# A change to a kernel

A Trainium2 kernel in raw Bass. Each change is traced through the code before it is run; then its result is given, and at the end why.

## The inputs

From the reference program:

~~~python
kernel_name = 'mk_audio_tower_d1_tok_audfeat1024_r4_ddba73'
~~~

The reference program's inputs, by name, type and shape:

~~~text
x: float32 [16, 256, 128]
L0_tok_W: float32 [256, 640]
L0_tok_b: float32 [256]
L0_tok_gamma: float32 [256]
L0_tok_beta: float32 [256]
L0_tok_running_mean: float32 [256]
L0_tok_running_var: float32 [256]
L0_attn_Wq: float32 [256, 256]
L0_attn_Wk: float32 [256, 256]
L0_attn_Wv: float32 [256, 256]
L0_attn_Wo: float32 [256, 256]
L0_attn_bo: float32 [256]
L0_attn_rel_emb: float32 [32, 16]
L0_ffn_w_gate: float32 [768, 256]
L0_ffn_w_up: float32 [768, 256]
L0_ffn_w_down: float32 [256, 768]
~~~

## The kernel

This version passes the check below. Parts that the changes do not touch are left out, as marked.

~~~python
import itertools
import math
from contextlib import ExitStack
import numpy as np
import concourse.bass as bass
from concourse import mybir
F32, F16, BF16 = mybir.dt.float32, mybir.dt.float16, mybir.dt.bfloat16
I16, U16, I32 = mybir.dt.int16, mybir.dt.uint16, mybir.dt.int32
ALU = mybir.AluOpType
ACT = mybir.ActivationFunctionType
X = mybir.AxisListType.X
ABSMAX = bass.bass_isa.ReduceOp.absmax
B, T, D = 16, 256, 128
CTX = 5
N = T - CTX + 1
TT = N // 2
C = 256
H, DH = 16, 16
KT = C // 128
NP = 256
G = 4
# ... lines 22 to 43 left out
def audio_tower(nc, x, cw, cb, gamma, beta, rmean, rvar, wq, wk, wv, wo, bo, rel, wg, wu, wd, hot, eyes, out):
    with ExitStack() as ctx:
# ... lines 46 to 52 left out
        res = nc.dram_tensor("res", (B, TT, 2 * C), F32)
        up_raw = nc.dram_tensor("up_raw", (CH, 2, 128, UW), F32)
        identf = sb("identf", [128, 128])
        x2t = sb("x2t", [128, B, KT, N])
# ... lines 57 to 61 left out
        amax_x = sb("amax_x", [128, B])
        names = """nhalf_set ff_in0 ff_in1 ff_in2 biasN_in cw_in w_loaded wspread ff_in ffT_ps ff_hi ff_lo consts wamax wall wpow winv_s wdq_s wdq_i wdq_w wT_ps wT_hi wT_lo wabs lines_ps lines_sb
            lines_dram bias_in flipT_ps biasT_r vec_ready rstd_ps cbx_r vec_in ident anti_in var_in pool_init dve_init act_init
            x_in xT_ps xh_r xl_r conv_ps relu_r v1_r h_r hb_r bns_r mv_r ve_r rstd_r nb_r xn_r
            xnT_ps xnh_r xnl_r q_ps k_ps v_ps qh_r ql_r kh_r kl_r va_r stack_in
            p1_ps mx_r mT_ps mneg_r mneg_in p2_ps sb_r exp_r pv_ps osb_r oT_ps rc_r on_r onT_ps onh_r onl_r
            wo_ps h2_r spilled bns2_r mv2_r ve2_r rstd2_r nb2_r nm2_r nm_r xn2_r x2T_ps x2_r ax_r
# ... lines 69 to 73 left out
        def wait(eng, name, count):
            if isinstance(count, int) and count <= 0:
                return
            eng.wait_ge(S[name], count)
# ... lines 78 to 101 left out
        va = [sba(f"va{i}", [128, 2, H, 32]) for i in range(2)]
        qh, ql, kh, kl = (sba(n, [128, 2, NP], F16) for n in ("qh", "ql", "kh", "kl"))
        mneg = sba("mneg", [H, NP], F16)
# ... lines 105 to 112 left out
        xh, xl = sba("xh", [128, T], F16), sba("xl", [128, T], F16)
        h = sba("h", [128, 2, C])
        hall = sba("hall", [128, B, 2 * C])
        bns, bns2 = sba("bns", [128, 2, 6]), sba("bns2", [128, 2, 6])
        mv, mv2 = sba("mv", [128, 2, 2]), sba("mv2", [128, 2, 2])
        ve, ve2 = sba("ve", [128, 2]), sba("ve2", [128, 2])
        rstd, rstd2 = sba("rstd", [128, 2]), sba("rstd2", [128, 2])
        nb, nb2 = sba("nb", [128, 2]), sba("nb2", [128, 2])
        xn, xn2 = sba("xn", [128, 2, C]), sba("xn2", [128, 2, C])
        xnh, xnl = sba("xnh", [128, KT, N], F16), sba("xnl", [128, KT, N], F16)
# ... lines 123 to 125 left out
        osb = sba("osb", [128, G, N])
        rc = sba("rc", [128, 2, H])
        on = sba("on", [128, 2, C])
        onh, onl = sba("onh", [128, KT, N], F16), sba("onl", [128, KT, N], F16)
        x2_f = x2t[:].rearrange("p b k n -> p (b k n)")
        hall_f = hall[:].rearrange("p b n -> p (b n)")
        xn2_f, on_f = (v[:].rearrange("p t c -> p (t c)") for v in (xn2, on))
        pt_f = pt[:].rearrange("p a b n -> p (a b n)")
        sbr_f = sbr[:].rearrange("p a n -> p (a n)")
        osb_f = osb[:].rearrange("p g n -> p (g n)")
# ... lines 136 to 146 left out
        sq_dram = [wq, wk, wv, wo]
# ... lines 148 to 269 left out
        def dve_first(dve):
            nc.vector.memset(nhalf[:], -0.5).then_inc(S["nhalf_set"], 1)
            nc.vector.memset(epsc[:], EPS).then_inc(S["nhalf_set"], 1)
            nc.vector.memset(minus[:], -1.0).then_inc(S["nhalf_set"], 1)
            nc.vector.memset(lt_s[:, 0:TT - 1], MASKED).then_inc(S["lines_sb"], 1)
            nc.vector.memset(ln_s[:, N:LINE], MASKED).then_inc(S["lines_sb"], 1)
            for t in kS:
                nc.vector.memset(t[:].rearrange("p h n -> p (h n)").bitcast(F32), TWO_ONES
                                 ).then_inc(S["dve_init"], 1)
            for t in (qh, ql, kh, kl):
                nc.vector.memset(t[:, :, N:NP], 0.0).then_inc(S["dve_init"], 1)
            nc.vector.memset(mneg[:, N:NP], 0.0).then_inc(S["dve_init"], 1)
            dve.wait_ge(S["lines_ps"], 2)
            nc.vector.tensor_copy(lt_s[:, TT - 1:LINE], ps[0:H, 0, TT - 1:LINE]).then_inc(S["lines_sb"], 1)
            nc.vector.tensor_copy(ln_s[:, 0:N], ps[0:H, 1, 0:N]).then_inc(S["lines_sb"], 1)
            dve.wait_ge(S["cw_in"], 16)
            nc.vector.tensor_reduce(wam[:, 0:1], cw_n.rearrange("p a b -> p (a b)"), X, ALU.max,
                                    apply_absolute_value=True).then_inc(S["wamax"], 1)
            dve_step(dve, -3, 1)
            power(dve, 0, 1, 1, 4, 256)
            dve.wait_ge(S["winv_s"], 1)
            for j in range(len(banks)):
                lo_of(dve, j)
            dve.wait_ge(S["w_loaded"], 64)
            for i in range(4):
                nc.vector.tensor_reduce(wam[:, 1 + i:2 + i], sq_n[:, i].rearrange("p a b -> p (a b)"), X,
                                        ALU.max, apply_absolute_value=True).then_inc(S["wamax"], 1)
            dve.wait_ge(S["vec_in"], 80)
            dve.wait_ge(S["rstd_ps"], 1)
            nc.vector.tensor_tensor(bc[:, 1, :].rearrange("p (j k) -> p j k", k=KT),
                                    bc[:, 1, :].rearrange("p (j k) -> p j k", k=KT),
                                    ps[:, 0, 0:C].rearrange("p (k j) -> p j k", k=KT), ALU.mult
                                    ).then_inc(S["vec_ready"], 1)
            dve.wait_ge(S["vec_ready"], 3)
            nc.vector.tensor_tensor(shift, shift, bc[:, 1, :], ALU.mult).then_inc(S["vec_ready"], 1)
            dve.wait_ge(S["vec_ready"], 4)
            nc.vector.tensor_tensor(bc[:, 2, :], bc[:, 2, :], shift, ALU.subtract).then_inc(S["vec_ready"], 1)
            dve.wait_ge(S["anti_in"], 16)
            nc.vector.tensor_copy(antib[0:TT], anti[0:TT]).then_inc(S["dve_init"], 1)
            power(dve, 1, 5, 2, 5, 0)
            dve.wait_ge(S["winv_s"], 2)
            nc.vector.tensor_scalar(qks[:, 0:1], wscale[:, W_Q:W_Q + 1], DH ** -0.5, None, ALU.mult
                                    ).then_inc(S["dve_init"], 1)
            nc.vector.tensor_copy(qks[:, 1:2], wscale[:, W_K:W_K + 1]).then_inc(S["dve_init"], 1)
            for t in va:
                nc.vector.memset(t[:, :, :, DH:32], 1.0).then_inc(S["dve_init"], 1)
            lo_of(dve, len(banks))
            lo_of(dve, len(banks) + 1)
        def act_first(act):
            act.dma_start(identf[:], eyes[:, 0:128]).then_inc(S["ident"], 16)
            act.dma_start(anti, eyes[:, 128:128 + TT]).then_inc(S["anti_in"], 16)
            act.dma_start(var, rvar.rearrange("(p k) -> p k", p=128)).then_inc(S["var_in"], 16)
            for i, v in enumerate(vec_dram):
                dst = bc[:, i, :] if i < 4 else shift
                act.dma_start(dst, bcast(v)).then_inc(S["vec_in"], 16)
            act_step(act, -3, 1)
            act.wait_ge(S["winv_s"], 1)
            for j in range(len(banks)):
                hi_of(act, j)
            act.wait_ge(S["winv_s"], 2)
            for j in range(2):
                hi_of(act, len(banks) + j)
        def pe_first(pe):
            pe.wait_ge(S["consts"], 32)
            for i in range(2):
                nc.tensor.matmul(ps[0:H, i, 0:LINE], rel_s, hot_s[:, i * LINE:(i + 1) * LINE],
                                 start=True, stop=True).then_inc(S["lines_ps"], 1)
            pe.wait_ge(S["ident"], 16)
            pe.wait_ge(S["cw_in"], 16)
            for j, group in enumerate(banks):
                for n, g in enumerate(group):
                    last = nc.tensor.transpose(ps[:, 2 + j, n * 128:(n + 1) * 128], g[0], identf[:])
                last.then_inc(S["wT_ps"], 1)
            pe_step(pe, -3, 1)
            spread(pe, 0, 1, 4, 256)
            pe.wait_ge(S["vec_ready"], 2)
            pe.wait_ge(S["lines_sb"], 4)
            for k in range(KT):
                last = nc.tensor.transpose(ps[:, 0, k * 128:(k + 1) * 128], var[:, k:k + 1].broadcast_to([128, 128]),
                                           identf[:])
            last.then_inc(S["rstd_ps"], 1)
            spread(pe, 1, 5, 5, 0)
        OB, MB = 4, 6
# ... lines 353 to 383 stand in the diff
        def step_order(engine, b):
            order, extra = ORDERS[engine]
            if not isinstance(b, int):
                return order
            todo = []
            for st in order:
                if runs(b, st[1]):
# ... lines 391 to 401 stand in the diff
            return not isinstance(b, int) or 0 <= b + off < B
        def misc_free(pe, stage, b):
            if stage not in misc_at:
                return
            r, i = misc_at[stage]
            i -= 1
            for back in range(5):
                while i >= 0:
                    _, name, per, n, off = MISC[r][i]
                    if runs(b - back if isinstance(b, int) else b, off):
                        return wait(pe, name, per * (b - back + off) + n)
                    i -= 1
                i += len(MISC[r])
        def score_free(pe, st, b):
            i = PIECES.index(st) - 4
            for back in range(5):
                while i >= 0:
                    kind, off, n = PIECES[i]
                    if runs(b - back if isinstance(b, int) else b, off):
                        return wait(pe, "sb_r" if kind == "P2" else "mx_r", 12 * (b - back + off) + n + 1)
                    i -= 4
                i += len(PIECES)
        def piece_heads(n):
            g, j = n // 3, n % 3
            if j == 2:
                return range(4 * g, 4 * g + 4), TT
            return range(4 * g + 2 * j, 4 * g + 2 * j + 2), N
        def three(out_ap, pairs):
            todo = []
            for (ah, al), (bh, bl) in pairs:
                todo += [(ah, bh), (al, bh), (ah, bl)]
            for i, (a, w) in enumerate(todo):
                last = nc.tensor.matmul(out_ap, a, w, start=(i == 0), stop=(i == len(todo) - 1))
            return last
        def pe_step(pe, b, par):
            odd = 1 - par
            for st in step_order("pe", b):
                name, off = st[0], st[1]
                part = st[2] if len(st) > 2 else 0
                c = b + off
                if name in misc_bank:
                    bank = ps[:, misc_bank[name], :]
                if name == "ffT":
                    wait(pe, "wdq_w", 1)
                    wait(pe, "sb_r", 12 * B)
                    for n, g in enumerate(ff_banks[part]):
                        last = nc.tensor.transpose(ps[:, FF_BANK[part], n * 128:(n + 1) * 128], g[0], identf[:])
                    last.then_inc(S["ffT_ps"], 1)
                elif name == "ffspread":
                    wait(pe, "sb_r", 12 * B)
                    spread(pe, 5, 6, 3, 0)
                elif name == "flip":
                    pe.wait_ge(S["bias_in"], 16)
                    pe.wait_ge(S["anti_in"], 16)
                    wait(pe, "biasT_r", part - 1)
                    nc.tensor.matmul(ps[0:TT, OB + part % 2, 0:2 * N], anti[0:TT], flipT[0:TT, 2 * part:2 * part + 2],
                                     start=True, stop=True).then_inc(S["flipT_ps"], 1)
                elif name == "xT":
                    wait(pe, "x_in", 16 * (c + 1))
                    misc_free(pe, name, b)
                    nc.tensor.transpose(bank[:, 0:128], xin[:, 0], identf[:])
                    nc.tensor.transpose(bank[:, 128:256], xin[:, 1], identf[:]).then_inc(S["xT_ps"], 1)
                elif name == "conv":
                    if part == 0:
                        if isinstance(c, int) and c == 0:
                            wait(pe, "wT_lo", LO_CONV)
                        wait(pe, "xh_r", c + 1)
                        wait(pe, "xl_r", c + 1)
                        misc_free(pe, name, b)
                    t = part // 3
                    products = []
                    for i in range(CTX):
                        rows = slice(t * TT + i, t * TT + i + TT)
                        products += [(xh[:, rows], wcT[:, 0, i, :]), (xl[:, rows], wcT[:, 0, i, :]),
                                     (xh[:, rows], wcT[:, 1, i, :])]
                    for i in range(part % 3 * 5, part % 3 * 5 + 5):
                        last = nc.tensor.matmul(bank[0:TT, t * C:(t + 1) * C], *products[i], start=(i == 0),
                                                stop=False)
                    if part % 3 == 2:
                        if isinstance(c, int) and c == 0:
                            wait(pe, "cbx_r", CBX)
                        last = nc.tensor.matmul(bank[0:TT, t * C:(t + 1) * C], ones[:], cbx[:], start=False, stop=True)
                    if part == 5:
                        last.then_inc(S["conv_ps"], 1)
                elif name == "xnT":
                    wait(pe, "xn_r", 2 * (c + 1))
                    misc_free(pe, name, b)
                    for k in range(KT):
                        for t in range(2):
                            last = nc.tensor.transpose(bank[:, k * N + t * TT:k * N + (t + 1) * TT],
                                                       xn[0:TT, t, k * 128:(k + 1) * 128], identf[0:TT, 0:TT])
                    last.then_inc(S["xnT_ps"], 1)
                elif name in ("q", "k"):
                    w = wqT if name == "q" else wkT
                    if part == 0:
                        if isinstance(c, int) and c == 0:
                            wait(pe, "wT_lo", LO_Q if name == "q" else LO_K)
                        wait(pe, "xnh_r", c + 1)
                        wait(pe, "xnl_r", c + 1)
                        misc_free(pe, name, b)
                    cols = slice(part * 128, (part + 1) * 128)
                    todo = [(w[:, 0, k, cols], xnh[:, k]) for k in range(KT)]
                    todo += [(w[:, 0, k, cols], xnl[:, k]) for k in range(KT)]
                    todo += [(w[:, 1, k, cols], xnh[:, k]) for k in range(KT)]
                    for i, (a, v) in enumerate(todo):
                        last = nc.tensor.matmul(bank[:, part * N:(part + 1) * N], a, v, start=(i == 0),
                                                stop=(i == 5))
                    if part == 1:
                        last.then_inc(S[name + "_ps"], 1)
                elif name == "v":
                    if part == 0:
                        if isinstance(c, int) and c == 0:
                            wait(pe, "wT_lo", LO_V)
                        misc_free(pe, name, b)
                    rows = slice(part * TT, (part + 1) * TT)
                    last = three(bank[0:TT, part * C:(part + 1) * C],
                                 [((xnh[:, k, rows], xnl[:, k, rows]), (wvT[:, 0, k], wvT[:, 1, k]))
                                  for k in range(KT)])
                    if part == 1:
                        last.then_inc(S["v_ps"], 1)
                elif name == "P1":
                    if part == 0:
                        if isinstance(c, int) and c == 0:
                            wait(pe, "dve_init", INIT)
                            wait(pe, "biasN_in", 16)
                        wait(pe, "stack_in", 96 * (c + 1))
                    score_free(pe, st, b)
                    heads, w = piece_heads(part)
                    qt = slice(0, TT) if w == TT else slice(TT, N)
                    dst = ps[0:TT, score_bank[name, part], 0:2 * N]
                    nc.tensor.matmul(dst, antib[0:TT], biasN[0:TT, heads[0]:heads[-1] + 1, N - w:N],
                                     start=True, stop=True)
                    for n, hd in enumerate(heads):
                        last = nc.tensor.matmul(dst[:, n * w:(n + 1) * w], qS[odd][0:P1_ROWS, hd, qt],
                                                kS[odd][0:P1_ROWS, hd, 0:w], start=False, stop=True,
                                                skip_group_check=True)
                    last.then_inc(S["p1_ps"], 1)
                elif name == "mT":
                    wait(pe, "mx_r", 12 * (c + 1))
                    misc_free(pe, name, b)
                    for t in range(2):
                        last = nc.tensor.matmul(bank[0:H, t * TT:(t + 1) * TT], mx[0:TT, t, :], identf[0:TT, 0:TT],
                                                start=True, stop=True)
                    last.then_inc(S["mT_ps"], 1)
                elif name == "P2":
                    if part == 0:
                        wait(pe, "mneg_in", 16 * (c + 1))
                    score_free(pe, st, b)
                    heads, w = piece_heads(part)
                    kt = slice(TT, N) if w == TT else slice(0, TT)
                    for n, hd in enumerate(heads):
                        last = nc.tensor.matmul(ps[0:TT, score_bank[name, part], n * w:(n + 1) * w],
                                                kS[par][0:P2_ROWS, hd, kt], qS[par][0:P2_ROWS, hd, N - w:N],
                                                start=True, stop=True)
                    last.then_inc(S["p2_ps"], 1)
                elif name == "PV":
                    g, vc = part, va[odd if off else par]
# ... lines 559 to 567 stand in the diff
                        nc.tensor.matmul(ps[32 * i:32 * i + 32, OB + g % 2, 0:N], vc[0:TT, 0, 4 * g + i, :],
                                         p[:, i // 2, (i % 2) * N:(i % 2) * N + N], start=True, stop=True,
                                         skip_group_check=True)
                    for i in range(4):
                        last = nc.tensor.matmul(ps[32 * i:32 * i + 32, OB + g % 2, TT:N],
                                                vc[0:TT, 1, 4 * g + i, :], p[:, 2, i * TT:(i + 1) * TT],
                                                start=False, stop=True, skip_group_check=True)
                    last.then_inc(S["pv_ps"], 1)
                elif name in ("OT0", "OT1"):
                    t = int(name[2])
                    wait(pe, "osb_r", 4 * (c + 1))
                    misc_free(pe, name, b)
                    for g in range(G):
                        last = nc.tensor.transpose(bank[0:TT, g * 128:(g + 1) * 128],
                                                   osb[:, g, t * TT:(t + 1) * TT], identf[:])
                    last.then_inc(S["oT_ps"], 1)
                elif name == "onT":
                    wait(pe, "on_r", 2 * (c + 1))
                    misc_free(pe, name, b)
                    for k in range(KT):
                        for t in range(2):
                            last = nc.tensor.transpose(bank[:, k * N + t * TT:k * N + (t + 1) * TT],
                                                       on[0:TT, t, k * 128:(k + 1) * 128], identf[0:TT, 0:TT])
                    last.then_inc(S["onT_ps"], 1)
                elif name == "wo":
                    if part == 0:
                        if isinstance(c, int) and c == 0:
                            wait(pe, "wT_lo", LO_O)
                        wait(pe, "onh_r", c + 1)
                        wait(pe, "onl_r", c + 1)
                        misc_free(pe, name, b)
                    rows = slice(part * TT, (part + 1) * TT)
                    last = three(bank[0:TT, part * C:(part + 1) * C],
                                 [((onh[:, k, rows], onl[:, k, rows]), (woT[:, 0, k], woT[:, 1, k]))
                                  for k in range(KT)])
                    if part == 1:
                        last.then_inc(S["wo_ps"], 1)
                elif name == "x2T":
                    wait(pe, "xn2_r", 2 * (c + 1))
                    misc_free(pe, name, b)
                    for k in range(KT):
                        for t in range(2):
                            last = nc.tensor.transpose(bank[:, k * N + t * TT:k * N + (t + 1) * TT],
                                                       xn2[0:TT, t, k * 128:(k + 1) * 128], identf[0:TT, 0:TT])
                    last.then_inc(S["x2T_ps"], 1)
        def misc(stage):
            return ps[:, misc_bank[stage], :]
        def whole(ap):
            return ap[:].rearrange("p k n -> p (k n)")
        def hall_of(c):
            return hall[0:TT, c, :] if isinstance(c, int) else hall[0:TT, bass.ds(c, 1), :].rearrange("p a n -> p (a n)")
        def x2t_of(c):
            return x2t[:, c] if isinstance(c, int) else x2t[:, bass.ds(c, 1)].rearrange("p a k n -> p (a k) n")
        def ff_largest(dve, i):
            dve.wait_ge(S[f"ff_in{i}"], 16)
            nc.vector.tensor_reduce(ff_s[i], ff_n[i].rearrange("p (a b) -> p a b", b=BLOCK), X, ALU.max,
                                    apply_absolute_value=True).then_inc(S["wabs"], 1)
            dve.wait_ge(S["wabs"], i + 1)
            nc.vector.tensor_reduce(wam[:, 5 + i:6 + i], ff_s[i], X, ALU.max).then_inc(S["wamax"], 1)
            dve.wait_ge(S["wamax"], 6 + i)
            nc.vector.tensor_scalar(ff_s[i], ff_s[i], 1.0 / WQMAX, FLOOR, ALU.mult, ALU.max).then_inc(S["wdq_s"], 1)
            dve.wait_ge(S["wdq_s"], 2 * i + 1)
            nc.vector.reciprocal(ff_r[i], ff_s[i]).then_inc(S["wdq_s"], 1)
        def ff_integers(dve, i):
            v, vi = (t[i].rearrange("p (a b) -> p a b", b=BLOCK) for t in (ff_n, ff_i))
            dve.wait_ge(S["wdq_s"], 2 * i + 2)
            nc.vector.tensor_tensor(vi, v, ff_r[i].unsqueeze(2).broadcast_to([128, NB, BLOCK]), ALU.mult
                                    ).then_inc(S["wdq_i"], 1)
        def ff_values(dve, i):
            v, vi = (t[i].rearrange("p (a b) -> p a b", b=BLOCK) for t in (ff_n, ff_i))
            dve.wait_ge(S["wdq_i"], i + 1)
            nc.vector.tensor_tensor(v, vi, ff_s[i].unsqueeze(2).broadcast_to([128, NB, BLOCK]), ALU.mult
                                    ).then_inc(S["wdq_w"], 1)
        def dve_step(dve, b, par):
            for st in step_order("dve", b):
                name, off = st[0], st[1]
                c = b + off
                if name == "ffabs":
                    ff_largest(dve, 0)
                elif name == "ffint":
                    ff_integers(dve, 0)
                elif name == "ffval":
                    ff_values(dve, 0)
                elif name == "ffpow":
# ... lines 652 to 654 left out
                elif name == "fflo":
# ... lines 656 to 660 left out
                elif name == "P2":
# ... lines 662 to 670 left out
                elif name == "P1":
# ... lines 672 to 679 left out
                elif name == "xl":
                    wait(dve, "xh_r", c + 1)
                    wait(dve, "conv_ps", c)
                    nc.vector.tensor_tensor(xl[:], misc("xT")[:, 0:T], xh[:], ALU.subtract).then_inc(S["xl_r"], 1)
                elif name in ("stats", "stats2"):
                    if name == "stats":
                        src, m, s6, sfx, ready = h, mv, bns, "", "h_r"
                    else:
                        src, m, s6, sfx, ready = hall_of(c).rearrange("p (t c) -> p t c", t=2), mv2, bns2, "2", "h2_r"
# ... lines 689 to 698 left out
                elif name == "xnl":
                    wait(dve, "xnh_r", c + 1)
                    wait(dve, "v_ps", c)
                    nc.vector.tensor_tensor(whole(xnl), misc("xnT")[:, 0:2 * N], whole(xnh), ALU.subtract
                                            ).then_inc(S["xnl_r"], 1)
                elif name in ("ql", "kl"):
                    hi, lo, col = (qh, ql, 0) if name == "ql" else (kh, kl, 1)
# ... lines 706 to 710 left out
                elif name == "on":
# ... lines 712 to 717 left out
                    nc.vector.tensor_tensor(on[0:TT, t].rearrange("p (h e) -> p h e", e=DH), src[:, :, 0:DH],
                                            rc[0:TT, t].unsqueeze(2).broadcast_to([TT, H, DH]), ALU.mult
                                            ).then_inc(S["on_r"], 1)
                elif name == "onl":
                    wait(dve, "onh_r", c + 1)
                    wait(dve, "wo_ps", c)
                    nc.vector.tensor_tensor(whole(onl), misc("onT")[:, 0:2 * N], whole(onh), ALU.subtract
                                            ).then_inc(S["onl_r"], 1)
                elif name == "h2":
                    wait(dve, "wo_ps", c + 1)
                    wait(dve, "hb_r", c + 1)
                    nc.vector.scalar_tensor_tensor(hall_of(c), misc("wo")[0:TT], wscale[0:TT, W_O:W_O + 1], hall_of(c),
                                                   ALU.mult, ALU.add).then_inc(S["h2_r"], 1)
                elif name == "ax":
                    wait(dve, "x2_r", c + 1)
# ... lines 733 to 735 left out
        def act_step(act, b, par):
            odd = 1 - par
            for st in step_order("act", b):
                name, off = st[0], st[1]
                c = b + off
                if name == "ffhi":
# ... lines 742 to 745 left out
                                         scale=winv[:, group[0][4]:group[0][4] + 1]).then_inc(S["ff_hi"], 1)
                elif name == "P2":
                    n = st[2]
                    wait(act, "sb_r", 12 * c + n + 1)
                    wait(act, "pv_ps", 4 * c + n // 3 - 1)
                    nc.scalar.activation(pt[0:TT, n // 3 % 2, n % 3], sbr[0:TT, n % 4], ACT.Exp
                                         ).then_inc(S["exp_r"], 1)
                elif name == "whi":
                    hi_of(act, len(banks) + st[2])
                elif name == "flipT":
                    i = st[2]
                    act.wait_ge(S["flipT_ps"], i + 1)
                    nc.scalar.activation(biasT[0:TT, 2 * i:2 * i + 2].rearrange("p h n -> p (h n)"),
                                         ps[0:TT, OB + i % 2, 0:2 * N], ACT.Copy).then_inc(S["biasT_r"], 1)
                elif name == "osb":
                    g = st[2]
                    wait(act, "pv_ps", 4 * c + g + 1)
                    if g == 0:
                        wait(act, "oT_ps", 2 * c)
                    nc.scalar.activation(osb[:, g], ps[:, OB + g % 2, 0:N], ACT.Copy).then_inc(S["osb_r"], 1)
                elif name == "xh":
                    wait(act, "xT_ps", c + 1)
                    wait(act, "conv_ps", c)
                    nc.scalar.activation(xh[:], misc("xT")[:, 0:T], ACT.Copy).then_inc(S["xh_r"], 1)
                elif name == "relu":
                    wait(act, "conv_ps", c + 1)
                    wait(act, "xn_r", 2 * c)
                    wait(act, "hb_r", c)
                    nc.scalar.activation(h[0:TT], misc("conv")[0:TT].rearrange("p (t c) -> p t c", t=2), ACT.Relu,
                                         scale=wscale[0:TT, 0:1]).then_inc(S["relu_r"], 1)
                elif name in ("xn", "xn2"):
                    if name == "xn":
                        src, dst, r, o, sfx, read = h, xn, rstd, nb, "", "xnT_ps"
                    else:
                        src, dst, r, o, sfx, read = (hall_of(c).rearrange("p (t c) -> p t c", t=2), xn2, rstd2, nb2, "2",
                                                     "x2T_ps")
                    wait(act, f"nb{sfx}_r", c + 1)
                    wait(act, read, c)
                    for t in range(2):
                        nc.scalar.activation(dst[0:TT, t], src[0:TT, t], ACT.Identity, bias=o[0:TT, t:t + 1],
                                             scale=r[0:TT, t:t + 1]).then_inc(S[f"xn{sfx}_r"], 1)
                elif name == "mneg":
                    wait(act, "mT_ps", c + 1)
                    wait(act, "mneg_in", 16 * c)
                    nc.scalar.activation(mneg[:, 0:N], misc("mT")[0:H, 0:N], ACT.Copy, scale=-1.0
                                         ).then_inc(S["mneg_r"], 1)
                elif name == "xnh":
                    wait(act, "xnT_ps", c + 1)
                    wait(act, "v_ps", c)
                    nc.scalar.activation(whole(xnh), misc("xnT")[:, 0:2 * N], ACT.Copy).then_inc(S["xnh_r"], 1)
                elif name in ("qh", "kh"):
                    hi, col = (qh, 0) if name == "qh" else (kh, 1)
                    if isinstance(c, int) and c == 0:
                        wait(act, "dve_init", INIT)
                    wait(act, name[0] + "_ps", c + 1)
                    wait(act, "stack_in", 96 * c)
                    nc.scalar.activation(hi[:, :, 0:N], misc(name[0])[:, 0:2 * N].rearrange("p (m n) -> p m n", m=2),
                                         ACT.Copy, scale=qks[:, col:col + 1]).then_inc(S[name + "_r"], 1)
                elif name == "va":
                    wait(act, "v_ps", c + 1)
                    wait(act, "pv_ps", 4 * (c - 1))
                    nc.scalar.activation(va[odd][0:TT, :, :, 0:DH],
                                         misc("v")[0:TT].rearrange("p (t h e) -> p t h e", t=2, h=H), ACT.Copy,
                                         scale=wscale[0:TT, W_V:W_V + 1]).then_inc(S["va_r"], 1)
                elif name == "onh":
                    wait(act, "onT_ps", c + 1)
                    wait(act, "wo_ps", c)
                    nc.scalar.activation(whole(onh), misc("onT")[:, 0:2 * N], ACT.Copy).then_inc(S["onh_r"], 1)
                elif name == "x2":
                    wait(act, "x2T_ps", c + 1)
                    nc.scalar.activation(x2t_of(c), misc("x2T")[:, 0:2 * N].rearrange("p (k n) -> p k n", k=KT),
                                         ACT.Copy).then_inc(S["x2_r"], 1)
        def pool_norm(pool, c, m, v, r, o, sfx):
            wait(pool, f"mv{sfx}_r", 2 * (c + 1))
            wait(pool, f"xn{sfx}_r", 2 * c)
            nc.gpsimd.tensor_tensor(v[0:TT], m[0:TT, :, 1], epsc[0:TT], ALU.add).then_inc(S[f"ve{sfx}_r"], 1)
            nc.gpsimd.tensor_tensor(o[0:TT], m[0:TT, :, 0], minus[0:TT], ALU.mult).then_inc(S[f"nm{sfx}_r"], 1)
            wait(pool, f"ve{sfx}_r", c + 1)
            nc.gpsimd.tensor_tensor(r[0:TT], v[0:TT], nhalf[0:TT], ALU.pow).then_inc(S[f"rstd{sfx}_r"], 1)
            wait(pool, f"rstd{sfx}_r", c + 1)
            wait(pool, f"nm{sfx}_r", c + 1)
            nc.gpsimd.tensor_tensor(o[0:TT], o[0:TT], r[0:TT], ALU.mult).then_inc(S[f"nb{sfx}_r"], 1)
        def pool_step(pool, b, par):
            if runs(b, -1):
                pool_norm(pool, b - 1, mv2, ve2, rstd2, nb2, "2")
            if runs(b, 2):
                c = b + 2
                wait(pool, "relu_r", c + 1)
                nc.gpsimd.tensor_tensor(h[0:TT], h[0:TT], bc[0:TT, 1:2, :].broadcast_to([TT, 2, C]), ALU.mult
                                        ).then_inc(S["v1_r"], 1)
                wait(pool, "v1_r", c + 1)
                nc.gpsimd.tensor_tensor(h[0:TT], h[0:TT], bc[0:TT, 2:3, :].broadcast_to([TT, 2, C]), ALU.add
                                        ).then_inc(S["h_r"], 1)
            if runs(b, 2):
                pool_norm(pool, c, mv, ve, rstd, nb, "")
                wait(pool, "h_r", c + 1)
                hc = hall_of(c).rearrange("p (t c) -> p t c", t=2)
                nc.gpsimd.tensor_tensor(hc, h[0:TT], bc[0:TT, 3:4, :].broadcast_to([TT, 2, C]), ALU.add
                                        ).then_inc(S["hb_r"], 1)
        def load_x(sp, c):
            unregistered(sp, c)
            wait(sp, "xT_ps", c)
            src = x[c] if isinstance(c, int) else x[bass.ds(c, 1)].rearrange("a t d -> (a t) d")
            sp.dma_start(xin[:], src.rearrange("(a p) d -> p a d", p=128)).then_inc(S["x_in"], 16)
        def sp_step(sp, b, par):
            odd = 1 - par
            if runs(b, 0):
                unregistered(sp, b)
                wait(sp, "mneg_r", b + 1)
                sp.dma_start(qS[par][P1_ROWS:P2_ROWS], mneg[:]).then_inc(S["mneg_in"], 16)
            if isinstance(b, int) and b == B - 1:
                wait(sp, "p1_ps", 12 * B)
                wait(sp, "conv_ps", B)
                sp.dma_start(ff_view(0), ff_dram[0]).then_inc(S["ff_in0"], 16)
            if runs(b, 1):
                c = b + 1
                if isinstance(c, int) and c == 0:
                    wait(sp, "pool_init", 2)
                    wait(sp, "dve_init", INIT)
                for nm, dst, parts in (("q", qS[odd], ((qh, (0, 2)), (ql, (1,)))),
                                       ("k", kS[odd], ((kh, (0, 1)), (kl, (2,))))):
                    done = valued(sp, 12 * (c - 1))
                    for (src, rows), ready in zip(parts, ("h_r", "l_r")):
                        wait(sp, nm + ready, c + 1)
                        if ready == "h_r":
                            wait(sp, "p2_ps", done)
                        for i in rows:
                            sp.dma_start(dst[16 * i:16 * i + DH], src[:]).then_inc(S["stack_in"], 16)
            if runs(b, 3):
                load_x(sp, b + 3)
            if runs(b, -1):
                c = b - 1
                unregistered(sp, c)
                wait(sp, "h2_r", c + 1)
                if isinstance(c, int):
                    sp.dma_start(res.ap()[c], hall[0:TT, c, :]).then_inc(S["spilled"], 16)
                else:
                    sp.dma_start(res.ap()[bass.ds(c, 1)].rearrange("a p n -> (a p) n"),
                                 hall[0:TT, bass.ds(c, 1), :].rearrange("p a n -> p (a n)")).then_inc(S["spilled"], 16)
        INIT = 2 + 2 + 4 + 1 + 1 + 2
        with nc.Block() as block:
            @block.tensor
            def _(pe):
                pe_first(pe)
                for b in range(-2, 2):
                    pe_step(pe, b, b % 2)
                with pe.Fori(1, 6) as k:
                    for par in range(2):
                        pe_step(pe, 2 * k + par, par)
                for b in range(12, 17):
                    pe_step(pe, b, b % 2)
            @block.vector
            def _(dve):
                dve_first(dve)
                for b in range(-2, 2):
                    dve_step(dve, b, b % 2)
                with dve.Fori(1, 6) as k:
                    for par in range(2):
                        dve_step(dve, 2 * k + par, par)
                for b in range(12, 17):
                    dve_step(dve, b, b % 2)
            @block.scalar
            def _(act):
                act_first(act)
                for b in range(-2, 2):
                    act_step(act, b, b % 2)
                with act.Fori(1, 6) as k:
                    for par in range(2):
                        act_step(act, 2 * k + par, par)
                for b in range(12, 17):
                    act_step(act, b, b % 2)
            @block.gpsimd
            def _(pool):
                pool_first(pool)
                for b in range(-2, 2):
                    pool_step(pool, b, b % 2)
                with pool.Fori(1, 6) as k:
                    for par in range(2):
                        pool_step(pool, 2 * k + par, par)
                for b in range(12, 17):
                    pool_step(pool, b, b % 2)
            @block.sync
            def _(sp):
# ... lines 929 to 936 left out
                sp.wait_ge(S["spilled"], 16 * B)
# ... lines 938 to 941 left out
        scalars = """ax pax ag pag au pau ap pap ao pao t least_g least_u least_p least_o
# ... lines 943 to 961 left out
        SPREAD = ["ax", "ag", "au", "ap", "ao"]
# ... lines 963 to 1053 left out
        with nc.Block() as block:
            @block.vector
            def _(dve):
                nc.vector.tensor_reduce(col["ax"], amax_x[:], X, ALU.max).then_inc(S["ared"], 1)
                gathered(dve, "ax")
# ... lines 1059 to 1184 left out
            def _(pe):
                over_partitions(pe, "ax")
# ... lines 1187 to 1339 left out
def kernel(x, L0_tok_W, L0_tok_b, L0_tok_gamma, L0_tok_beta, L0_tok_running_mean, L0_tok_running_var, L0_attn_Wq,
# ... lines 1341 to 1345 left out
    given = dict(x=x, cw=L0_tok_W, cb=L0_tok_b, gamma=L0_tok_gamma, beta=L0_tok_beta, rmean=L0_tok_running_mean,
                 rvar=L0_tok_running_var, wq=L0_attn_Wq, wk=L0_attn_Wk, wv=L0_attn_Wv, wo=L0_attn_Wo, bo=L0_attn_bo,
# ... lines 1348 to 1352 left out
    out = nc.dram_tensor("out", (B, N, C), F32, kind="ExternalOutput").ap()
# ... lines 1354 to 1356 left out
~~~

## The check

Each version is built for the chip and then run in the instruction-level simulator with its race detector on. The run must end, and the outputs must be finite and agree with the reference within bounds. A version can fail by a data race, a semaphore race, a deadlock, NaN or inf, wrong values, a read of memory that it has not written, or a refusal by the build. The simulator fills memory that was never written with NaN and refuses most reads of bytes that still belong to an earlier tile. The race detector takes semaphore waits and drains, with what follows from them, as order. Queue order serves between TensorE's matmuls and transposes, except in the row-tile case below; on another engine it does not order a compute instruction's write after an earlier compute instruction's read, whatever the distance. It also counts as data races, when nothing orders them, two engines on one PSUM bank and 32-partition quadrant, reads included; two matmuls from different row tiles of one tiling mode into one bank and quadrant; and two Pool instructions in which different Q7 cores both read or both write the same 16 partitions, the cores being counted from each operand's start partition. A wait on an engine's compute instruction covers its earlier compute instructions. Most reads of SBUF or PSUM bytes last written under another tensor's name are refused, padding included.

## Change 1, to the kernel above

~~~diff
--- before.py
+++ after.py
@@ -353,31 +353,31 @@
         def pieces(kind, off, first, end):
             return [(kind, off, n) for n in range(first, end)]
         P2, P1 = pieces("P2", 0, 0, 12), pieces("P1", 1, 0, 12)
-        PE_ORDER = [("mT", 0, 0), ("q", 1, 0), ("q", 1, 1), ("k", 1, 0), ("k", 1, 1)] + P2[0:4] + [
-                    ("conv", 2, 0), P2[4], ("conv", 2, 1), ("x2T", -1, 0), P2[5], ("conv", 2, 2), P2[6], ("PV", 0, 0),
+        PE_ORDER = [("mT", 0, 0), ("OT0", -1, 0), ("OT1", -1, 0), ("q", 1, 0), ("q", 1, 1), ("k", 1, 0), ("k", 1, 1)
+                    ] + P2[0:3] + [("onT", -1, 0), P2[3], ("conv", 2, 0), P2[4], ("conv", 2, 1), ("wo", -1, 0),
+                    ("wo", -1, 1), P2[5], ("conv", 2, 2), P2[6], ("PV", 0, 0),
                     ("conv", 2, 3), P2[7], ("conv", 2, 4), P2[8], ("conv", 2, 5), P2[9], ("PV", 0, 1), P2[10], P2[11],
-                    ("v", 1, 0), P1[0], ("v", 1, 1), P1[1], ("PV", 0, 2), P1[2], P1[3], ("xT", 3, 0), P1[4],
-                    ("PV", 0, 3), P1[5], P1[6], ("OT0", 0, 0), ("OT1", 0, 0), P1[7], P1[8], ("onT", 0, 0), P1[9],
-                    P1[10], ("xnT", 2, 0), P1[11], ("wo", 0, 0), ("wo", 0, 1)]
-        DVE_ORDER = [("h2", -1), ("stats2", -1), ("ql", 1), ("kl", 1), ("ax", -2)] + P2 + P1[0:4] + [
-                     ("stats", 2), P1[4], ("xl", 3), P1[5], ("on", 0, 0), P1[6], ("on", 0, 1), P1[7], P1[8], P1[9],
-                     ("onl", 0), P1[10], P1[11], ("xnl", 2)]
-        ACT_ORDER = [("mneg", 0), ("qh", 1), ("kh", 1), ("xn2", -1)] + P2[0:3] + [("x2", -1)] + P2[3:7] + [
+                    ("v", 1, 0), P1[0], ("v", 1, 1), P1[1], ("PV", 0, 2), P1[2], ("x2T", -1, 0), P1[3], ("xT", 3, 0),
+                    P1[4], ("PV", 0, 3)] + P1[5:11] + [("xnT", 2, 0), P1[11]]
+        DVE_ORDER = [("on", -1, 0), ("on", -1, 1), ("ql", 1), ("kl", 1), ("ax", -2)] + P2[0:3] + [("onl", -1)
+                     ] + P2[3:7] + [("h2", -1)] + P2[7:9] + [("stats2", -1)] + P2[9:12] + P1[0:4] + [
+                     ("stats", 2), P1[4], P1[5], ("xl", 3)] + P1[6:12] + [("xnl", 2)]
+        ACT_ORDER = [("mneg", 0), ("qh", 1), ("kh", 1)] + P2[0:3] + [("onh", -1)] + P2[3:7] + [
                      ("osb", 0, 0)] + P2[7:10] + [("relu", 2)] + P2[10:12] + [
-                     ("osb", 0, 1), ("va", 1), ("osb", 0, 2), ("xh", 3), ("osb", 0, 3), ("xn", 2), ("onh", 0),
-                     ("xnh", 2)]
+                     ("osb", 0, 1), ("xn2", -1), ("va", 1), ("osb", 0, 2), ("x2", -1), ("xh", 3), ("osb", 0, 3),
+                     ("xn", 2), ("xnh", 2)]
         FF_BANKS = len(ff_banks)
         FF_BANK = [0, 1, 2]
         FF_DVE = {(-2, ("stats", 2)): [("wlo", 0, 2)], (-1, P1[2]): [("wlo", 0, 3)],
-                  (B - 1, P2[11]): [("ffabs", 0)], (B - 1, ("on", 0, 1)): [("ffint", 0)],
-                  (B - 1, ("onl", 0)): [("ffval", 0), ("ffpow", 0)],
-                  (B, ("stats2", -1)): [("fflo", 0, j) for j in range(FF_BANKS)], (B, ("ax", -2)): [("ax", -1)]}
+                  (B - 1, P2[11]): [("ffabs", 0)], (B, ("on", -1, 1)): [("ffint", 0)],
+                  (B, ("onl", -1)): [("ffval", 0), ("ffpow", 0)], (B, ("ax", -2)): [],
+                  (B, ("stats2", -1)): [("fflo", 0, j) for j in range(FF_BANKS)] + [("ax", -1)]}
         FF_ACT = {(-2, ("relu", 2)): [("whi", 0, 2)], (-1, ("relu", 2)): [("whi", 0, 3)],
                   (-1, ("va", 1)): [("flipT", 0, i) for i in range(4)],
                   (-1, ("xh", 3)): [("flipT", 0, i) for i in range(4, 8)],
-                  (B - 1, ("onh", 0)): [("ffhi", 0, j) for j in range(FF_BANKS)]}
-        FF_PE = {(B - 1, ("onT", 0, 0)): [("ffspread", 0, 0)],
-                 (B - 1, ("wo", 0, 1)): [("ffT", 0, j) for j in range(FF_BANKS)]}
+                  (B, ("onh", -1)): [("ffhi", 0, j) for j in range(FF_BANKS)]}
+        FF_PE = {(B, ("onT", -1, 0)): [("ffspread", 0, 0)],
+                 (B, ("wo", -1, 1)): [("ffT", 0, j) for j in range(FF_BANKS)]}
         for i in range(8):
             FF_PE[-1, P1[i]] = [("flip", 0, i)]
         ORDERS = {"pe": (PE_ORDER, FF_PE), "dve": (DVE_ORDER, FF_DVE), "act": (ACT_ORDER, FF_ACT)}
@@ -391,11 +391,11 @@
                     todo += [st] + extra.get((b, st), [])
             return todo
         MISC = [[("q", "ql_r", 1, 1, 1), ("conv", "relu_r", 1, 1, 2), ("xnT", "xnl_r", 1, 1, 2)],
-                [("mT", "mneg_r", 1, 1, 0), ("k", "kl_r", 1, 1, 1), ("x2T", "x2_r", 1, 1, -1), ("v", "va_r", 1, 1, 1),
-                 ("xT", "xl_r", 1, 1, 3), ("OT0", "on_r", 2, 1, 0), ("onT", "onl_r", 1, 1, 0)]]
+                [("mT", "mneg_r", 1, 1, 0), ("OT0", "on_r", 2, 1, -1), ("k", "kl_r", 1, 1, 1), ("onT", "onl_r", 1, 1, -1),
+                 ("wo", "h2_r", 1, 1, -1), ("v", "va_r", 1, 1, 1), ("x2T", "x2_r", 1, 1, -1), ("xT", "xl_r", 1, 1, 3)]]
         misc_at = {m[0]: (r, i) for r, ring in enumerate(MISC) for i, m in enumerate(ring)}
         misc_bank = {name: MB + r for name, (r, i) in misc_at.items()}
-        misc_bank |= {"OT1": OB + 1, "wo": OB}
+        misc_bank["OT1"] = OB + 1
         PIECES = [st for st in PE_ORDER if st[0] in ("P1", "P2")]
         score_bank = {(kind, n): i % 4 for i, (kind, off, n) in enumerate(PIECES)}
         def runs(b, off):
@@ -559,9 +559,7 @@
                     wait(pe, "exp_r", 12 * c + 3 * (g + 1))
                     wait(pe, "va_r", c + 1)
                     wait(pe, "osb_r", 4 * c + g - 1)
-                    if g == 0:
-                        wait(pe, "h2_r", c)
-                    elif g == 1:
+                    if g == 1:
                         wait(pe, "on_r", 2 * c)
                     p = pt[0:TT, g % 2]
                     for i in range(4):
~~~

### Trace

1. Hunks in order.
 - `PE_ORDER`, `DVE_ORDER`, `ACT_ORDER`: `OT0`, `OT1`, `onT`, `wo`, `on`, `onh`, `onl` move from offset 0 to -1. `x2T`, `xn2`, `x2`, `h2`, `stats2` (already -1) move later in the step, and `xl` moves behind `P1[5]`.
 - `FF_*`: the first feed-forward weight work hangs on the moved stages at b = 16; `("ax", -1)` moves behind `fflo`.
 - `MISC` ring 1 (bank MB+1 = 7): new order, and `wo` joins it. `misc_bank` loses `wo` at bank 4.
 - PV: the g == 0 wait on `h2_r` goes.

2. Offsets and ranges. `runs` gives 0 <= b+off < 16. The peeled steps are b = -3 (on PE, DVE and ACT, in `pe_first`, `dve_first` and `act_first`), -2..1 and 12..16; `Fori(1, 6)` covers b = 2..11. A -1 stage first runs at b = 1 (c = 0) and last at b = 16 (c = 15), and `ax` at -2 needs b >= 2. Inside the loop every offset is valid: b = 2 gives c = 0 for `ax`, b = 11 gives c = 14 for `xT`. At b = 16 the -2 `ax` covers 14 and the extra covers 15, so nothing is skipped or doubled.

3. Does ring 1 match PE's issue order? PE touches bank 7 as mT, OT0, k, onT, wo, v, x2T, xT. The ring lists mT, OT0, k, onT, wo, v, x2T, xT: equal. The waits at a middle b are:
 - OT0: `mneg_r` b+1.
 - k: `on_r` 2(b-1)+1, the first `on` half, which is the only half that OT0 feeds.
 - onT: `kl_r` b+2.
 - wo: `onl_r` b.
 - v: `h2_r` b.
 - x2T: `va_r` b+2.
 - xT: `x2_r` b.
 - mT of the next step: `xl_r`.

 `onl` waits on `onh_r`, so both readers of onT are covered.

4. Edge steps of the ring. At b = 16 OT0 finds mT not running. It goes back to b = 15, skips xT (c = 18), and takes x2T with `x2_r` 15; x2T(14) is indeed the last use of bank 7 in step 15. onT skips k and finds OT0 (`on_r` 31), and its own wait asks for 32. x2T skips v and takes `h2_r` 16. At b = -1 k skips OT0 and mT and takes xT(1). At b = 1 x2T takes v(2). Each names the real predecessor.

5. Banks 4 and 5. PV g = 0 writes bank 4 without the `h2_r` wait. Is another reader left there? `wo` now sits in bank 7, so the last user is PV g = 2 of c-1, read by `osb` 2. `wait(pe, "osb_r", 4 * c + g - 1)` asks for 4c-1, which includes it.
 OT1 writes bank 5 for c = b-1 after `wait(pe, "osb_r", 4 * (c + 1))` = 4b, so `osb` 3 has read PV3. PV1 of b overwrites it after `wait(pe, "on_r", 2 * c)` = 2b, both halves of `on`(b-1). The flip matmuls used these banks at b = -1. PV0 of b = 0 needs `exp_r` 3 from ACT instructions behind the `flipT` reads, so those are covered.

6. SBUF reuse.
 - `osb` 0 of b waits on `oT_ps` 2b, hence both OT(b-1), now early in step b on PE.
 - `onh` and `onl` of b-1 wait on `wo_ps` b-1, so wo(b-2) is over.
 - `xn2` waits on `x2T_ps` b-1.
 - `h2` waits on `wo_ps` b and `hb_r` b.
 - `xn2` reads hall after `nb2_r`, which follows `mv2_r`, `stats2` and `h2`.
 - `va[odd]` waits on `pv_ps` 4b, so PV(b-1) has read it.
 
 The body of `on` is partly left out; its printed output and its increment count of two agree with the waits.

7. Deadlock, first half of a middle step. PE: mT, OT0, OT1, q, k, P2[0..2], onT. ACT's mneg follows mT and frees OT0. DVE's `on` pair needs only OT0 and OT1, then frees k; PE reaches OT1 before k. q uses xnh/xnl made in step b-1. `onh` and `onl` stand behind P2[2] on ACT and DVE, exactly where onT stands on PE. PE then passes P2[3], two conv parts and P2[4], whose score wait is P2[0]'s `sb_r`, and reaches wo. `h2` stands behind DVE P2[6]; PE issues wo before P2[5]. No cycle.

8. Second half. ACT P2[6] needs `pv_ps` 4b+1. PE issues PV0 before P2[7], and PV0 wants only exps 0..2. `stats2` after DVE P2[8] feeds Pool's first `pool_norm`, which feeds `xn2` after `osb` 1. PE's v needs `h2_r`, met earlier. `va` follows `xn2` on ACT, and x2T follows v on PE, so x2T's two waits (`xn2_r` 2b, `va_r` b+2) are met before PE moves on. `osb` 2 needs PV2, which is issued before x2T. `x2` then frees xT, `xh` follows, and DVE `xl` comes after P1[5].
 Could P1[5] on PE need `xl`? It waits on P1[1]'s `mx_r`, and PV3 before it wants `osb_r` 4b+2 and exp 12b+12, all earlier. No. Pool's relu work comes after its norm 2; `relu` is behind ACT P2[9] and does not depend on Pool's norm 2 of this step.

9. Step b = -1. Flip i follows P1[i] on PE and waits on `biasT_r` i-1. flip 2 needs flipT 0, behind va(0), whose v part 1 precedes flip 1. flip 6 needs flipT 4 and 5, behind `xh`(2); xT(2) precedes P1[4]. `stats`(1) and `xl`(2) block no needed P1 score. This closes too.

10. The feed-forward tail at b = 16.
 - PE: OT0, OT1, onT, ffspread, wo, ffT, x2T.
 - DVE: on, ffint, ax(14), onl, ffval, ffpow, h2, stats2, fflo, ax(15).
 - ACT: onh, ffhi, xn2, x2.

 ffT waits on `wdq_w` from ffval, which needs onl, hence onh, hence onT: all earlier on PE. ffhi needs ffpow and ffT, both reached before h2's results matter. xn2 needs stats2, which precedes fflo; fflo needs ffhi, already past. ax(15) needs x2(15), which needs x2T and xn2. Placing ax(15) last is the consistent place. Score banks 0..2 are guarded by `wait(pe, "sb_r", 12 * B)`.

11. Aliases: the ff arrays may lie over dead attention buffers, and those definitions are left out. What is printed keeps `ffint` behind `on` part 1, `ffval` behind `onl`, `ffhi` behind `onh` and `ffT` behind `wo` for the same c = 15. The SP load's waits on P1 and conv are untouched, so no printed line shows an earlier overwrite.

12. Wait values such as `x2_r` b-1+1 are affine in b like the other looped waits. No operand shape or engine changes; `wo` writes 2·256 fp32, one bank, as before.

13. Weighing: no ordering gap or cycle appears. The riskiest new access is `wo` in bank 7 between onT and v, closed by `("wo", "h2_r", 1, 1, -1)` and the preceding `onl_r` entry. The next is PV0 without `h2_r`, closed by `osb_r`. The residue is the unseen aliasing and the `on` body. The forecast is a pass.

Verdict before the run: it passes the check (chance of passing: 87 in 100).

### Result

The version passed the check. It also gave the right result on a Trainium2 chip.

## Why change 1 passed

A near version deadlocked:

~~~text
DeadlockException: Deadlock detected!
simulate(): machine quiescent with 8 timeline(s) still parked — deadlock:
  Core 0: ACT waits for PL, PL waits for DVE, DVE waits for PE, PE waits for ACT.
  The program has branches, so an instruction said to be still to come may never run.
  Core 0: ACT is stuck at I-3834 (Activation, kernel.py:783): nb2_r (Sem190) is 0 and must be >= 1. PL I-4562 (TensorTensor, kernel.py:825) would add 1, but comes 11 instructions after I-4545, where PL is stuck; 7 more instructions would add to it.
[cut]
~~~

From that version to this one:

~~~diff
--- before.py
+++ after.py
@@ -825,4 +825,6 @@
             nc.gpsimd.tensor_tensor(o[0:TT], o[0:TT], r[0:TT], ALU.mult).then_inc(S[f"nb{sfx}_r"], 1)
         def pool_step(pool, b, par):
+            if runs(b, -1):
+                pool_norm(pool, b - 1, mv2, ve2, rstd2, nb2, "2")
             if runs(b, 2):
                 c = b + 2
@@ -839,6 +841,4 @@
                 nc.gpsimd.tensor_tensor(hc, h[0:TT], bc[0:TT, 3:4, :].broadcast_to([TT, 2, C]), ALU.add
                                         ).then_inc(S["hb_r"], 1)
-            if runs(b, -1):
-                pool_norm(pool, b - 1, mv2, ve2, rstd2, nb2, "2")
         def load_x(sp, c):
             unregistered(sp, c)
~~~

The riskiest place is step b = 1, where the delayed second normalisation first runs. ACT now has `xn2` after `osb` 1, and `xn2` waits on `nb2_r` from Pool. PE has `("x2T", -1, 0)` before `P1[3]`, and `x2T` waits on `xn2_r`. DVE has `P1[0:4]` before `("stats", 2)`, which feeds the first norm's `mv_r`.

The line that keeps this open is `pool_norm(pool, b - 1, mv2, ve2, rstd2, nb2, "2")` at the top of `pool_step`. It needs only `stats2`, which DVE issues before its last P2 pieces, so `xn2`, `x2T` and P1[3] can proceed, then `stats`.

In the near version that call stands last, behind `pool_norm(pool, c, mv, ve, rstd, nb, "")`. Pool then needs `stats`, which needs P1[3], which is behind `x2T`, which needs `xn2`, which needs Pool. The message prints this ring: ACT, PL, DVE, PE, ACT, with `nb2_r` at 0 where 1 is needed (c = 0). It names ACT's wait and says the `nb2_r` increment lies 11 instructions beyond Pool's stop. Pool at `mv_r`, DVE at P1[3] and PE at `x2T` are likely.

The rule comes from code and message: each engine takes its waits in program order, so a cycle among them never clears.

The trace in hindsight. The forecast was right. Step 8 decided it: "`stats2` after DVE P2[8] feeds Pool's first `pool_norm`, which feeds `xn2` after `osb` 1". It used the right Pool order but never said that the order is what breaks a cycle, and step 13 ranked `wo` in bank 7 as riskiest instead.

Step 9 is false in "flip 6 needs flipT 4 and 5": the wait is `biasT_r` part - 1 = 5, met by flipT 0 to 4, so flipT 5 is not needed.

Steps 3 (the `on` halves), 6, 10 (`ffhi`, `fflo`, `ffpow`) and 11 rested partly on left-out lines. The simulator pass settles the aliasing doubt for the checker, and the correct chip result is separate evidence.

To carry over. When stages move to a later step or later place on several engines, also trace the order on an engine whose list the change leaves alone, here `pool_step`: each result that a moved stage waits for must not stand behind work that needs that stage.
